# A change to a kernel

A Trainium2 kernel in Tile for eight cores. Each change is traced through the code before it is run; then its result is given, and at the end why.

## The inputs

From the reference program:

~~~python
kernel_name = 'mk_xattn_ffn_d1_seqx_r4_e16a37'
~~~

The reference program's inputs, by name, type and shape, before any split over the cores:

~~~text
x: bfloat16 [128, 128, 256]
ctx_1024: bfloat16 [128, 128, 256]
L0_xattn_wq_w: bfloat16 [256, 256]
L0_xattn_wq_b: bfloat16 [256]
L0_xattn_wk_w: bfloat16 [256, 256]
L0_xattn_wk_b: bfloat16 [256]
L0_xattn_wv_w: bfloat16 [256, 256]
L0_xattn_wv_b: bfloat16 [256]
L0_xattn_wo_w: bfloat16 [256, 256]
L0_xattn_wo_b: bfloat16 [256]
L0_ffn_Wg: bfloat16 [8, 256]
L0_ffn_ln_scale: bfloat16 [8, 256]
L0_ffn_ln_bias: bfloat16 [8, 256]
L0_ffn_W1: bfloat16 [8, 256, 64]
L0_ffn_b1: bfloat16 [8, 64]
L0_ffn_W2: bfloat16 [8, 64, 256]
L0_ffn_b2: bfloat16 [8, 256]
~~~

## The kernel

This version passes the check below.

~~~python
from concourse import mybir
from concourse.bass import MemoryType
from concourse.libnrt import PhysicalAddress, get_dma_mask_from_physical, logical_to_physical_core_id
BF = mybir.dt.bfloat16
F32 = mybir.dt.float32
EN = mybir.EngineType
ALU = mybir.AluOpType
ACTF = mybir.ActivationFunctionType
AX = mybir.AxisListType
C8 = ("core_a", "core_b", "hbm")
EPS = 1e-5
BIG = 1e30
PRE = "L0_xattn_"
FF = "L0_ffn_"
def input_shard_spec():
    return {"x": (C8, None, None), "ctx_1024": (C8, None, None)}
def kernel(tc, ins, outs):
    nc = tc.nc
    out = outs[0]
    x_d, c_d = ins["x"], ins["ctx_1024"]
    V, S, T, G = nc.vector, nc.scalar, nc.tensor, nc.gpsimd
    NG, GB = 4, 4
    NB = NG * GB
    from contextlib import ExitStack
    with ExitStack() as es:
        cp = es.enter_context(tc.sbuf_pool(name="const", bufs=1))
        wp = es.enter_context(tc.sbuf_pool(name="work", bufs=2))
        ps = es.enter_context(tc.tile_pool(name="psS", bufs=1, space=MemoryType.PSUM))
        po_p = es.enter_context(tc.tile_pool(name="psO", bufs=1, space=MemoryType.PSUM))
        pm = es.enter_context(tc.tile_pool(name="psM", bufs=3, space=MemoryType.PSUM))
        def mm_tile(shape, dt=F32):
            return pm.tile(shape, dt, tag="M", name="pm")
        xg, cg = [None] * NG, [None] * NG
        def load(g):
            cg[g] = cp.tile([128, GB, 256], BF, name=f"c{g}")
            xg[g] = cp.tile([128, GB, 256], BF, name=f"x{g}")
            nc.sync.dma_start(out=xg[g][:], in_=x_d[GB * g : GB * g + GB].rearrange("b t d -> t b d"))
            nc.sync.dma_start(out=cg[g][:], in_=c_d[GB * g : GB * g + GB].rearrange("b t d -> t b d"))
        load(0)
        wnat = {}
        for nme in ("wk", "wq", "wv", "wo"):
            w = cp.tile([128, 2, 256], BF, name=nme + "_n")
            nc.scalar.dma_start(out=w[:], in_=ins[f"{PRE}{nme}_w"].rearrange("(k p) d -> p k d", p=128))
            wnat[nme] = w
        w1n = cp.tile([128, 2, 8, 64], BF, name="w1n")
        w2n = cp.tile([128, 4, 256], BF, name="w2n")
        sA = cp.tile([128, 256], BF, name="sA")
        sB = cp.tile([128, 256], BF, name="sB")
        b2p = cp.tile([128, 256], BF, name="b2p")
        G.memset(sA[:], 0.0)
        G.memset(sB[:], 0.0)
        G.memset(b2p[:], 0.0)
        bqc = cp.tile([128, 2], BF, name="bqc")
        bvc = cp.tile([128, 2], BF, name="bvc")
        bor = cp.tile([1, 256], BF, name="bor")
        b1r = cp.tile([1, 512], BF, name="b1r")
        nc.scalar.dma_start(out=bqc[:], in_=ins[PRE + "wq_b"].rearrange("(k p) -> p k", p=128))
        load(1)
        load(2)
        load(3)
        nc.sync.dma_start(out=bvc[:], in_=ins[PRE + "wv_b"].rearrange("(k p) -> p k", p=128))
        nc.sync.dma_start(out=bor[:], in_=ins[PRE + "wo_b"].rearrange("(o d) -> o d", o=1))
        for k in range(2):
            nc.sync.dma_start(out=w1n[:, k], in_=ins[FF + "W1"][:, 128 * k : 128 * k + 128, :].rearrange("e p h -> p e h"))
        nc.sync.dma_start(out=w2n[:], in_=ins[FF + "W2"].rearrange("e h d -> (e h) d").rearrange("(k p) d -> p k d", p=128))
        for j in range(4):
            nc.sync.dma_start(out=sA[32 * j : 32 * j + 8, :], in_=ins[FF + "ln_bias"][:, :])
        nc.sync.dma_start(out=sB[0:8, :], in_=ins[FF + "ln_scale"][:, :])
        nc.sync.dma_start(out=sB[32:40, :], in_=ins[FF + "Wg"][:, :])
        nc.sync.dma_start(out=b2p[0:8, :], in_=ins[FF + "b2"][:, :])
        nc.sync.dma_start(out=b1r[:], in_=ins[FF + "b1"].rearrange("(o e) h -> o (e h)", o=1))
        ident = cp.tile([128, 128], BF, name="ident")
        G.memset(ident[:], 0.0)
        G.affine_select(out=ident[:], in_=ident[:], pattern=[[-1, 128]], compare_op=ALU.not_equal,
                        fill=1.0, base=0, channel_multiplier=1)
        mhalf = cp.tile([128, GB], F32, name="mhalf")
        G.memset(mhalf[:], -0.5)
        bot = cp.tile([128, 1], F32, name="bot")
        for j in range(4):
            G.memset(bot[32 * j : 32 * j + 32, :], 1.0)
            G.memset(bot[32 * j : 32 * j + 16, :], 0.0)
        desc = cp.tile([128, GB, 8], F32, name="desc")
        G.iota(desc[:], pattern=[[0, GB], [-1, 8]], base=8, channel_multiplier=0,
               allow_small_or_imprecise_dtypes=True)
        onesr = cp.tile([1, 128], BF, name="onesr")
        G.memset(onesr[:], 1.0)
        selr = cp.tile([1, 128], BF, name="selr")
        G.memset(selr[:], 0.0)
        G.memset(selr[:].rearrange("o (j e) -> o j e", j=4)[:, :, 0:8], 1.0)
        mskw = cp.tile([128, 512], F32, name="mskw")
        G.memset(mskw[:], 0.0)
        for j in range(4):
            sl = mskw[32 * j : 32 * j + 32, :].rearrange("p (e h) -> p e h", e=8)
            G.affine_select(out=sl, in_=sl, pattern=[[-1, 8], [0, 64]], compare_op=ALU.not_equal,
                            fill=BIG, base=-8, channel_multiplier=1)
        va = [cp.tile([128, GB, 16, 17], BF, name=f"va{i}") for i in range(2)]
        for t in va:
            G.memset(t[:, :, :, 16:17], 1.0)
        ohx = [cp.tile([128, GB, 4, 32], BF, name=f"ohx{i}") for i in range(2)]
        for t in ohx:
            G.memset(t[:], 0.0)
        def wT(nme, eng):
            pt = mm_tile([128, 2, 256], BF)
            for m in range(2):
                for k in range(2):
                    T.transpose(pt[:, m, k * 128 : (k + 1) * 128], wnat[nme][:, k, m * 128 : (m + 1) * 128], ident[:])
            w = cp.tile([128, 2, 256], BF, name=nme + "T")
            (S.copy if eng is S else V.tensor_copy)(out=w[:], in_=pt[:])
            return w
        def trans(src, dst, k, eng):
            pt = mm_tile([128, 2, 512], BF)
            for kk in range(2):
                for b in range(GB):
                    T.transpose(pt[:, kk, b * 128 : (b + 1) * 128], src[:, b, kk * 128 : (kk + 1) * 128], ident[:])
                if kk == 0:
                    yield
            (S.copy if eng is S else V.tensor_copy)(out=dst[:], in_=pt[:])
            yield
        def normalize(src, double, dst, eng):
            st = wp.tile([128, GB, 6], F32, name="st")
            mv = wp.tile([128, GB, 2], F32, name="mv")
            rs = wp.tile([128, GB], F32, name="rs")
            for b in range(GB):
                V.bn_stats(out=st[:, b, :], in_=src[:, b, :])
            for b in range(GB):
                V.bn_aggr(out=mv[:, b, :], in_=st[:, b, :])
            s1, s2 = (1.0 + EPS, EPS * EPS) if double else (1.0, EPS)
            G.tensor_scalar(out=rs[:], in0=mv[:, :, 1], scalar1=s1, scalar2=s2, op0=ALU.mult, op1=ALU.add)
            G.tensor_tensor(out=rs[:], in0=rs[:], in1=mhalf[:], op=ALU.pow)
            for b in range(GB):
                eng.tensor_scalar(out=dst[:, b, :], in0=src[:, b, :], scalar1=mv[:, b, 0:1], scalar2=rs[:, b : b + 1],
                                  op0=ALU.subtract, op1=ALU.mult)
        wts = {}
        qT, qo, kT, xres, cTs, xTs, xns = {}, {}, {}, {}, {}, {}, {}
        bqf = cp.tile([128, 2], F32, name="bqf")
        V.tensor_copy(out=bqf[:], in_=bqc[:])
        def A_pre(g):
            xns[g] = wp.tile([128, GB, 256], BF, name="xn")
            normalize(xg[g], False, xns[g], V)
        def A(g):
            cT = wp.tile([128, 2, 512], BF, name="cT")
            yield from trans(cg[g], cT, 0, S if g else V)
            if g == 0:
                wts["wk"] = wT("wk", S)
                yield
            kT[g] = wp.tile([128, 2, 512], BF, name="kT")
            for m in range(2):
                pk = mm_tile([128, 512])
                for k in range(2):
                    T.matmul(pk[:], lhsT=wts["wk"][:, k, m * 128 : (m + 1) * 128], rhs=cT[:, k, :], start=k == 0, stop=k == 1)
                S.copy(out=kT[g][:, m, :], in_=pk[:])
                yield
            if g == 0:
                wts["wq"] = wT("wq", S)
                yield
            xT = wp.tile([128, 2, 512], BF, name="xT")
            yield from trans(xns[g], xT, 0, V)
            qT[g] = wp.tile([128, 2, 512], BF, name="qT")
            qo[g] = wp.tile([128, 2, 512], BF, name="qo")
            for m in range(2):
                pq = mm_tile([128, 512])
                for k in range(2):
                    T.matmul(pq[:], lhsT=wts["wq"][:, k, m * 128 : (m + 1) * 128], rhs=xT[:, k, :], start=k == 0, stop=k == 1)
                V.tensor_scalar(out=qT[g][:, m, :], in0=pq[:], scalar1=bqf[:, m : m + 1], scalar2=None, op0=ALU.add)
                V.tensor_scalar(out=qo[g][:, m, :], in0=qT[g][:, m, :], scalar1=bot[:], scalar2=None, op0=ALU.mult)
                yield
            if g == 0:
                wts["wv"] = wT("wv", S)
                yield
            vt = va[g % 2]
            for b2 in range(GB // 2):
                pv = mm_tile([128, 2, 256])
                for i in range(2):
                    b = 2 * b2 + i
                    for k in range(2):
                        T.matmul(pv[:, i, :], lhsT=cT[:, k, b * 128 : (b + 1) * 128], rhs=wts["wv"][:, k, :], start=k == 0, stop=k == 1)
                S.copy(out=vt[:, 2 * b2 : 2 * b2 + 2, :, 0:16], in_=pv[:].rearrange("p b (h d) -> p b h d", h=16))
                yield
        bo = cp.tile([128, 256], F32, name="bo")
        def prep_o():
            wts["wo"] = wT("wo", S)
            bvb = cp.tile([128, 2, 128], BF, name="bvb")
            G.tensor_copy(out=bvb[:], in_=bvc[:].unsqueeze(2).to_broadcast([128, 2, 128]))
            pb = mm_tile([128, 256])
            for k in range(2):
                T.matmul(pb[:], lhsT=bvb[:, k, :], rhs=wts["wo"][:, k, :], start=k == 0, stop=False)
            T.matmul(pb[:], lhsT=onesr[:], rhs=bor[:], start=False, stop=True)
            S.copy(out=bo[:], in_=pb[:])
            yield
        lnT = cp.tile([128, 2, 2, 128], BF, name="lnT")
        w1s = cp.tile([128, 2, 8, 64], BF, name="w1s")
        em = cp.tile([128, 512], BF, name="em")
        def prep_f():
            pt = mm_tile([128, 2, 2, 128], BF)
            for k in range(2):
                T.transpose(pt[:, 0, k, :], sA[:, k * 128 : (k + 1) * 128], ident[:])
                T.transpose(pt[:, 1, k, :], sB[:, k * 128 : (k + 1) * 128], ident[:])
            S.copy(out=lnT[:], in_=pt[:])
            yield
            for k in range(2):
                G.tensor_tensor(out=w1s[:, k], in0=w1n[:, k], in1=lnT[:, 1, k, 0:8].unsqueeze(2).to_broadcast([128, 8, 64]), op=ALU.mult)
            pr = mm_tile([128, 512])
            for k in range(2):
                T.matmul(pr[:], lhsT=lnT[:, 0, k, :], rhs=w1n[:, k].rearrange("p e h -> p (e h)"), start=k == 0, stop=False)
            T.matmul(pr[:], lhsT=selr[:], rhs=b1r[:], start=False, stop=True)
            V.tensor_tensor(out=em[:], in0=pr[:], in1=mskw[:], op=ALU.add)
            yield
        def mkres(g):
            xres[g] = wp.tile([128, GB, 256], F32, name="xres")
            G.tensor_tensor(out=xres[g][:], in0=xg[g][:], in1=bo[:].unsqueeze(1).to_broadcast([128, GB, 256]), op=ALU.add)
        rec = cp.tile([128, NB, 16], F32, name="rec")
        x1, ans, pts, pos = {}, {}, {}, {}
        exps, gelus = {}, {}
        def scores(n):
            g, b = divmod(n, GB)
            bs = slice(b * 128, (b + 1) * 128)
            sp = [ps.tile([128, 2, 4, 128], F32, tag=f"S{hx}", name="sp") for hx in range(2)]
            for m in range(2):
                for p in range(2):
                    for j in range(4):
                        r = slice(32 * j, 32 * j + (32 if p else 16))
                        q = qo[g] if p else qT[g]
                        T.matmul(sp[j // 2][:, j % 2, 2 * m + p, :], lhsT=kT[g][r, m, bs], rhs=q[r, m, bs], start=True, stop=True,
                                 tile_position=(32 * j, 0))
            pts[n] = []
            for hx in range(2):
                pt = wp.tile([128, 2, 4, 128], BF, name=f"pt{hx}")
                e = S.activation(out=pt[:], in_=sp[hx][:], func=ACTF.Exp, scale=0.25)
                exps.setdefault(g, []).append(e)
                pts[n].append(pt)
        def av(n, hx):
            g, b = divmod(n, GB)
            if hx == 0:
                pos[n] = po_p.tile([128, 16, 17], F32, tag="O", name="po")
            for si in range(2):
                for mp in range(4):
                    h = (mp // 2) * 8 + 2 * (2 * hx + si) + mp % 2
                    T.matmul(pos[n][:, h, :], lhsT=pts[n][hx][:, si, mp, :], rhs=va[g % 2][:, b, h, :], start=True, stop=True)
            if hx == 1:
                if b == 0:
                    ans[g] = wp.tile([128, GB, 256], BF, name="an")
                rb = rec[:, n, :]
                V.reciprocal(out=rb, in_=pos[n][:, :, 16])
                V.tensor_tensor(out=ans[g][:, b, :].rearrange("p (h d) -> p h d", h=16), in0=pos[n][:, :, 0:16],
                                in1=rb.unsqueeze(2).to_broadcast([128, 16, 16]), op=ALU.mult)
        hTs, oTs, obs, hids = {}, {}, {}, {}
        def W(g):
            anT = wp.tile([128, 2, 512], BF, name="anT")
            yield from trans(ans[g], anT, 0, V)
            x1[g] = wp.tile([128, GB, 256], BF, name="x1", bufs=4)
            for b2 in range(GB // 2):
                pw = mm_tile([128, 2, 256])
                for i in range(2):
                    b = 2 * b2 + i
                    for k in range(2):
                        T.matmul(pw[:, i, :], lhsT=anT[:, k, b * 128 : (b + 1) * 128], rhs=wts["wo"][:, k, :], start=k == 0, stop=k == 1)
                V.tensor_tensor(out=x1[g][:, 2 * b2 : 2 * b2 + 2, :], in0=pw[:], in1=xres[g][:, 2 * b2 : 2 * b2 + 2, :], op=ALU.add)
                yield
            xh = wp.tile([128, GB, 256], BF, name="xh")
            normalize(x1[g], True, xh, V)
            yield
            yield
            hT = hTs[g] = wp.tile([128, 2, 512], BF, name="hT", bufs=3)
            yield from trans(xh, hT, 0, V)
            pl = mm_tile([128, GB, 8])
            for b in range(GB):
                for k in range(2):
                    T.matmul(pl[:, b, :], lhsT=hT[:, k, b * 128 : (b + 1) * 128], rhs=lnT[:, 1, k, 32:40], start=k == 0, stop=k == 1)
            mx = wp.tile([128, GB], F32, name="mx")
            eq = wp.tile([128, GB, 8], F32, name="eq")
            V.tensor_reduce(out=mx[:], in_=pl[:], axis=AX.X, op=ALU.max)
            V.tensor_tensor(out=eq[:], in0=pl[:], in1=mx[:].unsqueeze(2).to_broadcast([128, GB, 8]), op=ALU.is_ge)
            V.tensor_tensor(out=eq[:], in0=eq[:], in1=desc[:], op=ALU.mult)
            V.tensor_reduce(out=mx[:], in_=eq[:], axis=AX.X, op=ALU.max)
            oh = wp.tile([128, GB, 8], F32, name="oh")
            V.tensor_tensor(out=oh[:], in0=eq[:], in1=mx[:].unsqueeze(2).to_broadcast([128, GB, 8]), op=ALU.is_equal)
            ox = ohx[g % 2]
            V.tensor_copy(out=ox[:, :, :, 0:8], in_=oh[:].unsqueeze(2).to_broadcast([128, GB, 4, 8]))
            V.tensor_scalar(out=ox[:, :, :, 8:16], in0=ox[:, :, :, 0:8], scalar1=-1.0, scalar2=None, op0=ALU.add)
            yield
            yield
            po = mm_tile([128, 512], BF)
            for b in range(GB):
                T.transpose(po[:, b * 128 : (b + 1) * 128], ox[:, b].rearrange("p j e -> p (j e)"), ident[:])
            oT = oTs[g] = wp.tile([128, 512], BF, name="oT", bufs=3)
            V.tensor_copy(out=oT[:], in_=po[:])
            yield
        def F1(g):
            hid = hids[g] = wp.tile([128, 4, 512], BF, name="hid")
            ph = [ps.tile([128, 2, 512], F32, tag=f"S{i}", name="ph") for i in range(2)]
            gelus[g] = []
            for mt in range(4):
                r = slice(32 * mt, 32 * mt + 32)
                T.matmul(ph[mt // 2][:, mt % 2, :], lhsT=em[r, mt * 128 : (mt + 1) * 128], rhs=oTs[g][r, :], start=True, stop=False, tile_position=(32 * mt, 0))
            for mt in range(4):
                for k in range(2):
                    T.matmul(ph[mt // 2][:, mt % 2, :], lhsT=w1s[:, k].rearrange("p e h -> p (e h)")[:, mt * 128 : (mt + 1) * 128], rhs=hTs[g][:, k, :], start=False, stop=k == 1)
                if mt % 2:
                    ge = S.activation(out=hid[:, mt - 1 : mt + 1, :], in_=ph[mt // 2][:], func=ACTF.Gelu)
                    gelus[g].append(ge)
                yield
        def F2(g):
            ob = wp.tile([128, GB, 256], BF, name="ob", bufs=4)
            obs[g] = ob
            for b2 in range(GB // 2):
                pf = mm_tile([128, 2, 256])
                for i in range(2):
                    b = 2 * b2 + i
                    bs = slice(b * 128, (b + 1) * 128)
                    T.matmul(pf[:, i, :], lhsT=oTs[g][:, bs], rhs=b2p[:], start=True, stop=False)
                    for kt in range(4):
                        T.matmul(pf[:, i, :], lhsT=hids[g][:, kt, bs], rhs=w2n[:, kt, :], start=False, stop=kt == 3)
                    yield
                V.tensor_tensor(out=ob[:, 2 * b2 : 2 * b2 + 2, :], in0=pf[:], in1=x1[g][:, 2 * b2 : 2 * b2 + 2, :], op=ALU.add)
            send(g)
        big = cp.tile([128, 7, NB, 256], BF, name="big")
        es.enter_context(nc.named_scope("main"))
        cc = es.enter_context(tc.collective(replica_groups=[list(range(8))], shared_outs=[big[:]], sems=NG))
        def send(g):
            gs = slice(GB * g, GB * g + GB)
            for arm in tc.SwitchCoreId([EN.Pool, EN.SP]):
                r = arm.logical % 8
                base = arm.logical - r
                if r == 0:
                    tot = 0
                    for rr in range(1, 8):
                        pp = logical_to_physical_core_id(base + rr, arm.node_id_4, trn_type="TRN2")
                        tot += bin(get_dma_mask_from_physical(pp, arm.pa.phys)).count("1")
                    if g == 0:
                        cc.wait_entry_barrier(synchronizes=[big[:]])
                    nc.sync.dma_start(out=out[gs].rearrange("b t d -> t b d"), in_=obs[g][:])
                    cc.wait_inc(cc.sems[g], tot, acquire=[big[:, :, gs, :]])
                    for rr in range(1, 8):
                        o = NB * rr + GB * g
                        nc.sync.dma_start(out=out[o : o + GB].rearrange("b t d -> t b d"), in_=big[:, rr - 1, gs, :])
                else:
                    tp = logical_to_physical_core_id(base, arm.node_id_4, trn_type="TRN2")
                    pa = PhysicalAddress.from_phys(tp, node_id=arm.node_id_4)
                    cc.remote_dma(big[:, r - 1, gs, :], obs[g][:], remote_sem=cc.sems[g], pid=pa.pnc, routing_id=pa.rid,
                                  dma_engine_mask=get_dma_mask_from_physical(arm.pa.phys, tp))
        def after(a, b):
            tc.add_manual_dep(a.ins, b.ins.name,
                              mybir.DependencyInfo(mybir.DependencyClass.NoSync, mybir.DependencyReason.DATA), reason="table order")
        def run(*gens):
            for gen in gens:
                for _ in gen:
                    pass
        def chain(*gens):
            for gen in gens:
                yield from gen
        def steps(ns, filler, per):
            def take(k):
                for _ in range(k):
                    if next(filler, "end") == "end":
                        return
            for n in ns:
                scores(n)
                if n:
                    av(n - 1, 1)
                take(per)
                av(n, 0)
                take(per)
            for _ in filler:
                pass
        def last_av(n):
            av(n, 1)
            yield
        A_pre(0)
        run(A(0), prep_o())
        A_pre(1)
        mkres(0)
        steps(range(0, 4), chain(A(1), prep_f()), 2)
        A_pre(2)
        mkres(1)
        A_pre(3)
        steps(range(4, 8), chain(A(2), W(0)), 3)
        mkres(2)
        steps(range(8, 12), chain(W(1), A(3)), 3)
        mkres(3)
        run(F1(0), F1(1))
        after(gelus[0][0], exps[2][-1])
        steps(range(12, 16), chain(F2(0), F2(1), W(2)), 3)
        after(exps[3][0], gelus[1][-1])
        run(last_av(15))
        run(F1(2), W(3), F2(2), F1(3), F2(3))
        after(gelus[2][0], exps[3][-1])
~~~

## The check

Each version is built for the chip and then run in the instruction-level simulator with its race detector on. The run must end, and the outputs must be finite and agree with the reference within bounds. A version can fail by a data race, a semaphore race, a deadlock, NaN or inf, wrong values, a read of memory that it has not written, or a refusal by the build. The simulator fills memory that was never written with NaN and refuses most reads of bytes that still belong to an earlier tile. Tile gives a tile its slot at its first write; tiles of one tag take their slots in the order in which the code first writes them, while other ready work may be reordered; a deadlock over slots is found when the kernel is built.

## Change 1, to the kernel above

~~~diff
--- before.py
+++ after.py
@@ -19,7 +19,8 @@
     out = outs[0]
     x_d, c_d = ins["x"], ins["ctx_1024"]
     V, S, T, G = nc.vector, nc.scalar, nc.tensor, nc.gpsimd
-    NG, GB = 4, 4
+    NG, GB = 8, 2
+    GT = GB * 128
     NB = NG * GB
     from contextlib import ExitStack
     with ExitStack() as es:
@@ -37,6 +38,13 @@
             nc.sync.dma_start(out=xg[g][:], in_=x_d[GB * g : GB * g + GB].rearrange("b t d -> t b d"))
             nc.sync.dma_start(out=cg[g][:], in_=c_d[GB * g : GB * g + GB].rearrange("b t d -> t b d"))
         load(0)
+        ident = cp.tile([128, 128], BF, name="ident")
+        G.memset(ident[:], 0.0)
+        G.affine_select(out=ident[:], in_=ident[:], pattern=[[-1, 128]], compare_op=ALU.not_equal,
+                        fill=1.0, base=0, channel_multiplier=1)
+        warm = cp.tile([1, 2], F32, name="warm")
+        G.memset(warm[:], 0.0)
+        S.activation(out=warm[:, 1:2], in_=warm[:, 0:1], func=ACTF.Exp)
         wnat = {}
         for nme in ("wk", "wq", "wv", "wo"):
             w = cp.tile([128, 2, 256], BF, name=nme + "_n")
@@ -47,32 +55,30 @@
         sA = cp.tile([128, 256], BF, name="sA")
         sB = cp.tile([128, 256], BF, name="sB")
         b2p = cp.tile([128, 256], BF, name="b2p")
-        G.memset(sA[:], 0.0)
-        G.memset(sB[:], 0.0)
-        G.memset(b2p[:], 0.0)
         bqc = cp.tile([128, 2], BF, name="bqc")
         bvc = cp.tile([128, 2], BF, name="bvc")
         bor = cp.tile([1, 256], BF, name="bor")
         b1r = cp.tile([1, 512], BF, name="b1r")
-        nc.scalar.dma_start(out=bqc[:], in_=ins[PRE + "wq_b"].rearrange("(k p) -> p k", p=128))
+        nc.sync.dma_start(out=bqc[:], in_=ins[PRE + "wq_b"].rearrange("(k p) -> p k", p=128))
         load(1)
-        load(2)
-        load(3)
         nc.sync.dma_start(out=bvc[:], in_=ins[PRE + "wv_b"].rearrange("(k p) -> p k", p=128))
         nc.sync.dma_start(out=bor[:], in_=ins[PRE + "wo_b"].rearrange("(o d) -> o d", o=1))
+        load(2)
         for k in range(2):
             nc.sync.dma_start(out=w1n[:, k], in_=ins[FF + "W1"][:, 128 * k : 128 * k + 128, :].rearrange("e p h -> p e h"))
-        nc.sync.dma_start(out=w2n[:], in_=ins[FF + "W2"].rearrange("e h d -> (e h) d").rearrange("(k p) d -> p k d", p=128))
+        G.memset(sA[:], 0.0)
+        G.memset(sB[:], 0.0)
+        G.memset(b2p[:], 0.0)
         for j in range(4):
             nc.sync.dma_start(out=sA[32 * j : 32 * j + 8, :], in_=ins[FF + "ln_bias"][:, :])
         nc.sync.dma_start(out=sB[0:8, :], in_=ins[FF + "ln_scale"][:, :])
         nc.sync.dma_start(out=sB[32:40, :], in_=ins[FF + "Wg"][:, :])
         nc.sync.dma_start(out=b2p[0:8, :], in_=ins[FF + "b2"][:, :])
         nc.sync.dma_start(out=b1r[:], in_=ins[FF + "b1"].rearrange("(o e) h -> o (e h)", o=1))
-        ident = cp.tile([128, 128], BF, name="ident")
-        G.memset(ident[:], 0.0)
-        G.affine_select(out=ident[:], in_=ident[:], pattern=[[-1, 128]], compare_op=ALU.not_equal,
-                        fill=1.0, base=0, channel_multiplier=1)
+        load(3)
+        nc.sync.dma_start(out=w2n[:], in_=ins[FF + "W2"].rearrange("e h d -> (e h) d").rearrange("(k p) d -> p k d", p=128))
+        for g in range(4, NG):
+            load(g)
         mhalf = cp.tile([128, GB], F32, name="mhalf")
         G.memset(mhalf[:], -0.5)
         bot = cp.tile([128, 1], F32, name="bot")
@@ -93,10 +99,10 @@
             sl = mskw[32 * j : 32 * j + 32, :].rearrange("p (e h) -> p e h", e=8)
             G.affine_select(out=sl, in_=sl, pattern=[[-1, 8], [0, 64]], compare_op=ALU.not_equal,
                             fill=BIG, base=-8, channel_multiplier=1)
-        va = [cp.tile([128, GB, 16, 17], BF, name=f"va{i}") for i in range(2)]
+        va = [cp.tile([128, GB, 16, 17], BF, name=f"va{i}") for i in range(3)]
         for t in va:
             G.memset(t[:, :, :, 16:17], 1.0)
-        ohx = [cp.tile([128, GB, 4, 32], BF, name=f"ohx{i}") for i in range(2)]
+        ohx = [cp.tile([128, GB, 4, 32], BF, name=f"ohx{i}") for i in range(3)]
         for t in ohx:
             G.memset(t[:], 0.0)
         def wT(nme, eng):
@@ -108,7 +114,7 @@
             (S.copy if eng is S else V.tensor_copy)(out=w[:], in_=pt[:])
             return w
         def trans(src, dst, k, eng):
-            pt = mm_tile([128, 2, 512], BF)
+            pt = mm_tile([128, 2, GT], BF)
             for kk in range(2):
                 for b in range(GB):
                     T.transpose(pt[:, kk, b * 128 : (b + 1) * 128], src[:, b, kk * 128 : (kk + 1) * 128], ident[:])
@@ -138,36 +144,36 @@
             xns[g] = wp.tile([128, GB, 256], BF, name="xn")
             normalize(xg[g], False, xns[g], V)
         def A(g):
-            cT = wp.tile([128, 2, 512], BF, name="cT")
+            cT = wp.tile([128, 2, GT], BF, name="cT")
             yield from trans(cg[g], cT, 0, S if g else V)
             if g == 0:
                 wts["wk"] = wT("wk", S)
                 yield
-            kT[g] = wp.tile([128, 2, 512], BF, name="kT")
+            kT[g] = wp.tile([128, 2, GT], BF, name="kT", bufs=3)
+            pk = mm_tile([128, 2, GT])
             for m in range(2):
-                pk = mm_tile([128, 512])
                 for k in range(2):
-                    T.matmul(pk[:], lhsT=wts["wk"][:, k, m * 128 : (m + 1) * 128], rhs=cT[:, k, :], start=k == 0, stop=k == 1)
-                S.copy(out=kT[g][:, m, :], in_=pk[:])
-                yield
+                    T.matmul(pk[:, m], lhsT=wts["wk"][:, k, m * 128 : (m + 1) * 128], rhs=cT[:, k, :], start=k == 0, stop=k == 1)
+            S.copy(out=kT[g][:], in_=pk[:])
+            yield
             if g == 0:
                 wts["wq"] = wT("wq", S)
                 yield
-            xT = wp.tile([128, 2, 512], BF, name="xT")
+            xT = wp.tile([128, 2, GT], BF, name="xT")
             yield from trans(xns[g], xT, 0, V)
-            qT[g] = wp.tile([128, 2, 512], BF, name="qT")
-            qo[g] = wp.tile([128, 2, 512], BF, name="qo")
+            qT[g] = wp.tile([128, 2, GT], BF, name="qT", bufs=3)
+            qo[g] = wp.tile([128, 2, GT], BF, name="qo", bufs=3)
+            pq = mm_tile([128, 2, GT])
             for m in range(2):
-                pq = mm_tile([128, 512])
                 for k in range(2):
-                    T.matmul(pq[:], lhsT=wts["wq"][:, k, m * 128 : (m + 1) * 128], rhs=xT[:, k, :], start=k == 0, stop=k == 1)
-                V.tensor_scalar(out=qT[g][:, m, :], in0=pq[:], scalar1=bqf[:, m : m + 1], scalar2=None, op0=ALU.add)
-                V.tensor_scalar(out=qo[g][:, m, :], in0=qT[g][:, m, :], scalar1=bot[:], scalar2=None, op0=ALU.mult)
-                yield
+                    T.matmul(pq[:, m], lhsT=wts["wq"][:, k, m * 128 : (m + 1) * 128], rhs=xT[:, k, :], start=k == 0, stop=k == 1)
+            V.tensor_tensor(out=qT[g][:], in0=pq[:], in1=bqf[:].unsqueeze(2).to_broadcast([128, 2, GT]), op=ALU.add)
+            V.tensor_scalar(out=qo[g][:], in0=qT[g][:], scalar1=bot[:], scalar2=None, op0=ALU.mult)
+            yield
             if g == 0:
                 wts["wv"] = wT("wv", S)
                 yield
-            vt = va[g % 2]
+            vt = va[g % 3]
             for b2 in range(GB // 2):
                 pv = mm_tile([128, 2, 256])
                 for i in range(2):
@@ -206,7 +212,7 @@
             V.tensor_tensor(out=em[:], in0=pr[:], in1=mskw[:], op=ALU.add)
             yield
         def mkres(g):
-            xres[g] = wp.tile([128, GB, 256], F32, name="xres")
+            xres[g] = wp.tile([128, GB, 256], F32, name="xres", bufs=3)
             G.tensor_tensor(out=xres[g][:], in0=xg[g][:], in1=bo[:].unsqueeze(1).to_broadcast([128, GB, 256]), op=ALU.add)
         rec = cp.tile([128, NB, 16], F32, name="rec")
         x1, ans, pts, pos = {}, {}, {}, {}
@@ -235,7 +241,7 @@
             for si in range(2):
                 for mp in range(4):
                     h = (mp // 2) * 8 + 2 * (2 * hx + si) + mp % 2
-                    T.matmul(pos[n][:, h, :], lhsT=pts[n][hx][:, si, mp, :], rhs=va[g % 2][:, b, h, :], start=True, stop=True)
+                    T.matmul(pos[n][:, h, :], lhsT=pts[n][hx][:, si, mp, :], rhs=va[g % 3][:, b, h, :], start=True, stop=True)
             if hx == 1:
                 if b == 0:
                     ans[g] = wp.tile([128, GB, 256], BF, name="an")
@@ -245,9 +251,9 @@
                                 in1=rb.unsqueeze(2).to_broadcast([128, 16, 16]), op=ALU.mult)
         hTs, oTs, obs, hids = {}, {}, {}, {}
         def W(g):
-            anT = wp.tile([128, 2, 512], BF, name="anT")
+            anT = wp.tile([128, 2, GT], BF, name="anT")
             yield from trans(ans[g], anT, 0, V)
-            x1[g] = wp.tile([128, GB, 256], BF, name="x1", bufs=4)
+            x1[g] = wp.tile([128, GB, 256], BF, name="x1", bufs=8)
             for b2 in range(GB // 2):
                 pw = mm_tile([128, 2, 256])
                 for i in range(2):
@@ -260,7 +266,7 @@
             normalize(x1[g], True, xh, V)
             yield
             yield
-            hT = hTs[g] = wp.tile([128, 2, 512], BF, name="hT", bufs=3)
+            hT = hTs[g] = wp.tile([128, 2, GT], BF, name="hT", bufs=6)
             yield from trans(xh, hT, 0, V)
             pl = mm_tile([128, GB, 8])
             for b in range(GB):
@@ -274,33 +280,32 @@
             V.tensor_reduce(out=mx[:], in_=eq[:], axis=AX.X, op=ALU.max)
             oh = wp.tile([128, GB, 8], F32, name="oh")
             V.tensor_tensor(out=oh[:], in0=eq[:], in1=mx[:].unsqueeze(2).to_broadcast([128, GB, 8]), op=ALU.is_equal)
-            ox = ohx[g % 2]
+            ox = ohx[g % 3]
             V.tensor_copy(out=ox[:, :, :, 0:8], in_=oh[:].unsqueeze(2).to_broadcast([128, GB, 4, 8]))
             V.tensor_scalar(out=ox[:, :, :, 8:16], in0=ox[:, :, :, 0:8], scalar1=-1.0, scalar2=None, op0=ALU.add)
             yield
             yield
-            po = mm_tile([128, 512], BF)
+            po = mm_tile([128, GT], BF)
             for b in range(GB):
                 T.transpose(po[:, b * 128 : (b + 1) * 128], ox[:, b].rearrange("p j e -> p (j e)"), ident[:])
-            oT = oTs[g] = wp.tile([128, 512], BF, name="oT", bufs=3)
+            oT = oTs[g] = wp.tile([128, GT], BF, name="oT", bufs=6)
             V.tensor_copy(out=oT[:], in_=po[:])
             yield
         def F1(g):
-            hid = hids[g] = wp.tile([128, 4, 512], BF, name="hid")
-            ph = [ps.tile([128, 2, 512], F32, tag=f"S{i}", name="ph") for i in range(2)]
+            hid = hids[g] = wp.tile([128, 4, GT], BF, name="hid", bufs=3)
+            ph = ps.tile([128, 4, GT], F32, tag=f"S{g % 2}", name="ph")
             gelus[g] = []
             for mt in range(4):
                 r = slice(32 * mt, 32 * mt + 32)
-                T.matmul(ph[mt // 2][:, mt % 2, :], lhsT=em[r, mt * 128 : (mt + 1) * 128], rhs=oTs[g][r, :], start=True, stop=False, tile_position=(32 * mt, 0))
-            for mt in range(4):
+                T.matmul(ph[:, mt, :], lhsT=em[r, mt * 128 : (mt + 1) * 128], rhs=oTs[g][r, :], start=True, stop=False, tile_position=(32 * mt, 0))
                 for k in range(2):
-                    T.matmul(ph[mt // 2][:, mt % 2, :], lhsT=w1s[:, k].rearrange("p e h -> p (e h)")[:, mt * 128 : (mt + 1) * 128], rhs=hTs[g][:, k, :], start=False, stop=k == 1)
-                if mt % 2:
-                    ge = S.activation(out=hid[:, mt - 1 : mt + 1, :], in_=ph[mt // 2][:], func=ACTF.Gelu)
-                    gelus[g].append(ge)
-                yield
+                    T.matmul(ph[:, mt, :], lhsT=w1s[:, k].rearrange("p e h -> p (e h)")[:, mt * 128 : (mt + 1) * 128], rhs=hTs[g][:, k, :], start=False, stop=k == 1)
+                if mt == 1:
+                    yield
+            gelus[g].append(S.activation(out=hid[:], in_=ph[:], func=ACTF.Gelu))
+            yield
         def F2(g):
-            ob = wp.tile([128, GB, 256], BF, name="ob", bufs=4)
+            ob = wp.tile([128, GB, 256], BF, name="ob", bufs=8)
             obs[g] = ob
             for b2 in range(GB // 2):
                 pf = mm_tile([128, 2, 256])
@@ -348,6 +353,14 @@
         def chain(*gens):
             for gen in gens:
                 yield from gen
+        def mix(*gens):
+            gens = list(gens)
+            while gens:
+                for gen in list(gens):
+                    if next(gen, "end") == "end":
+                        gens.remove(gen)
+                    else:
+                        yield
         def steps(ns, filler, per):
             def take(k):
                 for _ in range(k):
@@ -365,22 +378,28 @@
         def last_av(n):
             av(n, 1)
             yield
+        def grp(g, *gens, per=4):
+            if g + 2 < NG:
+                A_pre(g + 2)
+            if g + 1 < NG:
+                mkres(g + 1)
+            parts = [A(g + 1)] if g + 1 < NG else []
+            steps(range(GB * g, GB * g + GB), mix(*parts, *gens), per)
         A_pre(0)
         run(A(0), prep_o())
         A_pre(1)
         mkres(0)
-        steps(range(0, 4), chain(A(1), prep_f()), 2)
-        A_pre(2)
-        mkres(1)
-        A_pre(3)
-        steps(range(4, 8), chain(A(2), W(0)), 3)
-        mkres(2)
-        steps(range(8, 12), chain(W(1), A(3)), 3)
-        mkres(3)
-        run(F1(0), F1(1))
-        after(gelus[0][0], exps[2][-1])
-        steps(range(12, 16), chain(F2(0), F2(1), W(2)), 3)
-        after(exps[3][0], gelus[1][-1])
+        grp(0, prep_f())
+        for g in range(1, 5):
+            grp(g, W(g - 1))
+        run(mix(chain(F1(0), F1(1)), W(4)))
+        run(mix(chain(F1(2), F1(3)), chain(F2(0), F2(1))))
+        after(gelus[0][0], exps[4][-1])
+        grp(5, chain(F2(2), F2(3)))
+        grp(6, W(5))
+        grp(7, W(6))
+        after(exps[5][0], gelus[3][-1])
         run(last_av(15))
-        run(F1(2), W(3), F2(2), F1(3), F2(3))
-        after(gelus[2][0], exps[3][-1])
+        run(mix(chain(F1(4), F1(5), F2(4), F1(6), F2(5), F2(6)), W(7)))
+        run(F1(7), F2(7))
+        after(gelus[4][0], exps[7][-1])
~~~

### Trace

1. The diff, hunk by hunk.
 - `NG, GB = 8, 2`, `GT = GB * 128`: 8 groups of 2 batches, NB stays 16. Collective semaphores go from 4 to 8, and every GB-shaped tile halves.
 - `ident` moves up. A new `warm` [1,2] tile gets a memset and an Exp.
 - The `sA`/`sB`/`b2p` memsets and several loads move; `bqc` moves to the sync queue; loads 4..7 are added.
 - `va` and `ohx` go from 2 to 3 tiles, indexed by `g % 3`.
 - `trans`, `cT`, `xT`, `anT`, `oT`, `hT` and `hid` shrink to GT. `kT`, `qT`, `qo`, `xres` and `hid` get bufs=3; `hT` and `oT` get 6; `x1` and `ob` get 8.
 - `A`: `pk` and `pq` become one [128,2,256] F32 bank each. The bias is added by a broadcast `tensor_tensor`.
 - `F1`: one `ph` [128,4,256] F32 (two banks), tag `S{g % 2}`, loops merged, one Gelu.
 - New `mix` and `grp`; a new main schedule and new `after` calls.

2. Moved loads. `G.memset(sA[:], 0.0)` still precedes `nc.sync.dma_start(out=sA[32 * j : ...` in code, so Tile orders the overlapping writes. `bqc` is loaded before `V.tensor_copy(out=bqf[:], in_=bqc[:])`. For g = 4..7, `load(g)` fills `xg` and `cg` before `A_pre` or `A` reads them. `warm[:, 0:1]` is written by the memset of the whole tile before Exp reads it, and column 1 is read by nobody. Closed.

3. `pk`: 2*256*4 = 2048 bytes, one bank. Does the second group's start spoil the first? For m=0 both k matmuls are issued, then m=1 starts. The Trainium skill's PSUM page says that a starting matmul clears the bank's bits and not its data. Group m=0 is already complete and is only read by `S.copy` afterwards. `pq` has the same order. The `tensor_tensor` has one PSUM input and `bqf` in SBUF as a [128,2,256] broadcast, which is legal by the one-PSUM-input limit. Channel m gets `bqf[:, m]`, as before. Closed.

4. `F1`: `ph` is 4*256*4 = 4096 bytes, two banks, with mt 0 and 1 in the first. In code, mt=0 runs em (start), w1s k=0, then k=1; only then does mt=1 run em with start. No group is open when the bits are cleared. Could row tiles 0 and 32 write one bank together? Two full-height w1s matmuls stand between them, and the TensorE page has MATMULs starting and completing in program order. The em write and the following full-height write to that bank are likewise issued in order; the skill's measured row-tile collision is for two tiles of one tiling mode. No failure is established here.

5. PSUM slots of tag M, 3 of them. `trans` holds `pt` across one yield and `F2` holds `pf` across two. `mix` runs at most two generators that hold such a tile: A with W, or A with F2, or the last chain with W(7). At most two are live in code order, so no cycle. For `S0`/`S1`, F1(0) takes S0 after scores(9), whose Exp readers are already in code; F1(1) takes S1; F1(2) takes S0 after the Gelu of F1(0). Closed.

6. SBUF slots of the deeper tags.
 - `xres`, 3: at grp(g), g-1 awaits `W(g - 1)`, g is waiting and `mkres(g + 1)` writes the third. grp(4) has 3, 4, 5. W(4) then reads 4, so grp(5) has 5, 6 and grp(6) has 5, 6, 7.
 - `xn`, 2: `A_pre(g + 2)` is written with g+1 live, while xn g ended in A(g). Two fit.
 - `hid`, 3: hid0 and hid1, then hid2. The Gelu writing hid3 comes in round 4 of the mix, while F2(0) read hid0 for the last time in round 2. Fits.
 - `hT` and `oT`, 6: W(0)..W(4) make at most five live; later 4..7 make four.
 - `va`: grp(g) touches g-1 (the pending half), g and g+1, which are distinct mod 3.
Closed. Total SBUF does not grow: halved tiles more than offset the added buffers.

7. Manual order. `after(gelus[0][0], exps[4][-1])` has the Gelu come after Exp of n=9, created earlier in code. `after(exps[5][0], gelus[3][-1])` has F1(3) traced before grp(5). `after(gelus[4][0], exps[7][-1])` is of the same form. All three agree with code order, so no cycle comes from these edges.

8. Producers of `ans` against `W`. In `steps`, each n runs `scores(n)`, `av(n - 1, 1)`, a take, `av(n, 0)`, a take. So the second half of n is traced only at n+1, and `ans[g][:, b, :]` is written only inside `if hx == 1:`. First trip: grp(1, W(0)) at n=2 runs scores(2), then av(1,1), which writes `ans[0][:, 1, :]`, then the take that starts W(0). Good. A middle trip, grp(4, W(3)): n=8 runs av(7,1), completing `ans[3]`, before W(3). Good.

9. Is `ans[4]` complete for `run(mix(chain(F1(0), F1(1)), W(4)))`? Group 4 is n = 8, 9. Within grp(4), n=9 runs scores(9), then av(8,1), which creates `ans[4]` and writes `[:, 0, :]`; then av(9,0), which writes only `pos[9]`. grp(4) ends there. `av(9, 1)`, the only writer of `ans[4][:, 1, :]`, is traced at n=10, inside `grp(5, chain(F2(2), F2(3)))`, two lines after W(4).

10. Does anything trace av(9,1) earlier? `last_av` is called only with 15, and `steps` drains only its filler. So W(4)'s `trans(ans[4], anT, 0, V)` transposes `src[:, b, ...]` for b = 0 and 1 with b=1 not yet written in code. Tile's dependencies follow code order: the later write becomes a write after this read, so it cannot supply the data. `last_av(15)` shows the contrast: it stands before W(7).

11. What do those bytes hold? Tag `an` has 2 slots from `bufs=2`. `ans[0]`, `ans[2]` and `ans[4]` follow each other through reused slots, and `ans[3]` is still live for part of the time. The slot was given to `ans[4]` at its b=0 write, so its second half last held an earlier `ans` tile's data. The simulator refuses most reads of bytes that still belong to an earlier tile.

12. Remaining places. W(5) in grp(6) follows av(11,1) at n=12; W(6) in grp(7) follows av(13,1) at n=14; W(7) follows `last_av(15)`. `send` runs for g = 0..7 in order, with `cc.sems[g]` of 8. `mix` removes finished generators from the list while iterating a copy, which is sound.

13. Weighing. The one fault established is the transpose in W(4) reading `ans[4][:, 1, :]` before av(9,1). It is certain on every schedule, because the reader comes before the only writer in code. It would give wrong values if let through, or the stale slot is refused at the read. Forecast: a read of bytes still belonging to an earlier tile.

Verdict before the run: it reads memory that it has not written, or goes out of bounds (chance of passing: 3 in 100).

### Result

The version failed with a data race.

~~~text
concourse.bass_interp.WorkerRaceCondition: Worker process crashed during simulation: 1 (exit code 1), 2 (exit code 1), 3 (exit code 1), 4 (exit code 1), 5 (exit code 1), 6 (exit code 1), 7 (exit code 1), 8 (exit code 1)
Worker 1 raised bass_rust.PsumBankConflict: PSUM bank conflict (core 0): PE WRITE(ph_1217) and the earlier PE WRITE(ph_1217) both use PSUM bank 0, partitions 0-31, and nothing orders them: the earlier instruction is PE instruction #986 and engine PE is only synchronized with PE instructions through #984. PSUM collision: two Tensor Engine matmuls from different row tiles (stationary operands at SBUF partitions 0 and 32, tiling mode 32x128) write the same PSUM bank quadrant (partitions 0-127 and 0-127) without ordering. The PE array runs different row tiles of one tiling mode concurrently; on tr [cut]
Prior Instruction I-1218 :  PE Matmult wait:S[Activation_88]>=40 out=[dt.float32@ph_1217_set:[[1024, 128], [1, 256]]] in=[dt.bfloat16@oT_656_set:[[256, 32], [1, 256]], dt.bfloat16@em_232_set:[[512, 32], [1, 128]]] start_tensor_calc=True stop_tensor_calc=False tile_size=(32, 128) tile_position=(0, 0) ldweights=False  layer=timed_kernel/main
Current Instruction I-1221 :  PE Matmult out=[dt.float32@ph_1217_set+256:[[1024, 128], [1, 256]]] in=[dt.bfloat16@oT_656_set+8192:[[256, 32], [1, 256]], dt.bfloat16@em_232_set+16512:[[512, 32], [1, 128]]] start_tensor_calc=True stop_tensor_calc=False tile_size=(32, 128) tile_position=(32, 0) ldweights=False  layer=timed_kernel/main
Prior Instruction Traceback:
File "kernel.py", line 395, in kernel
run(mix(chain(F1(0), F1(1)), W(4)))
File "kernel.py", line 351, in run
for _ in gen:
File "kernel.py", line 360, in mix
if next(gen, "end") == "end":
~~~

## Trying a fix

PE I-1218 (#986, row tile 0) and I-1221 (row tile 32) both write `ph_1217`, bank 0, unordered; the message is cut at "on tr". The change packs `ph` as `[128, 4, GT]`: 1024 bytes per `mt`, two to a 2048-byte bank, while `r = slice(32 * mt, ...)` still moves the row tile. The full-height writes between them did not satisfy the detector. Each bank of `ph` needs one row tile, or a wait or an explicit drain between two. `em` and `oT` hold equal copies in all four 32-row blocks, so rows 0-31 serve every `mt` and keep the packed tile. `scores` gives each `j` its own bank. Separately, steps 9 and 10 hold: `W(4)` reads `ans[4][:, 1, :]` before `av(9, 1)`, traced at n=10. It can move into `grp(5)`, whose first take follows that write.

~~~diff
--- before.py
+++ after.py
@@ -297,6 +297,6 @@
             gelus[g] = []
             for mt in range(4):
-                r = slice(32 * mt, 32 * mt + 32)
-                T.matmul(ph[:, mt, :], lhsT=em[r, mt * 128 : (mt + 1) * 128], rhs=oTs[g][r, :], start=True, stop=False, tile_position=(32 * mt, 0))
+                r = slice(0, 32)
+                T.matmul(ph[:, mt, :], lhsT=em[r, mt * 128 : (mt + 1) * 128], rhs=oTs[g][r, :], start=True, stop=False, tile_position=(0, 0))
                 for k in range(2):
                     T.matmul(ph[:, mt, :], lhsT=w1s[:, k].rearrange("p e h -> p (e h)")[:, mt * 128 : (mt + 1) * 128], rhs=hTs[g][:, k, :], start=False, stop=k == 1)
@@ -393,8 +393,8 @@
         for g in range(1, 5):
             grp(g, W(g - 1))
-        run(mix(chain(F1(0), F1(1)), W(4)))
+        run(F1(0), F1(1))
         run(mix(chain(F1(2), F1(3)), chain(F2(0), F2(1))))
         after(gelus[0][0], exps[4][-1])
-        grp(5, chain(F2(2), F2(3)))
+        grp(5, chain(F2(2), F2(3), W(4)))
         grp(6, W(5))
         grp(7, W(6))
~~~

All row-tiled writes of `ph` now use row tile 0, and its values are unchanged because the blocks are copies. `W(4)` follows `av(9, 1)` and ends before `ans[6]` is written. `xres` 4, 5 and 6 fill three slots; `A(6)` and the chain hold at most two M tiles. The risk is a pairing of full-height and row-tiled writes that the detector also rejects, or another hidden fault in the new schedule. Passing is likelier than not. Chance of passing: 83 in 100.

The patched version passed the check.

The run confirms that the patched version passes; it was not run on a chip. The patch cures both faults, though no run tested the row-tile hunk or the `W(4)` move alone. It gives up the mix of `W(4)` with `F1(0)` and `F1(1)`, and the distinct row tiles for the `em` matmuls. The copies in rows 32 to 127 of `em` are now unread and could go.

## Why change 1 failed

The rule is in the message and on the Trainium skill's PSUM page: different row tiles of one tiling mode may not write one bank at once, and software must order them. Before the change, `ph[mt // 2][:, mt % 2, :]` gave each row tile 512*4 = 2048 bytes, its own bank.

The second fault has its own rule: Tile takes its dependencies from code order, so a read traced before its only writer cannot get the data. Before the change, each `W(g)` ran after the `av(n, 1)` of its group's last n.

Chip harm from the first fault is unclear. The PSUM page measured such collisions, and the TensorE page says matmuls complete in order while row tiles overlap. Neither settles the case with full-height matmuls between.

The trace in hindsight. Step 4 went wrong. It asked the right question, then closed on "Two full-height w1s matmuls stand between them" and "the skill's measured row-tile collision is for two tiles of one tiling mode". Both `em` writes are tiles of one mode, 32 by 128. Nothing showed that issue order, or a matmul of another mode, orders them. The 1024-byte stride against a 2 KiB bank, beside the old one-bank-per-tile layout, was visible in the diff.

Steps 9 to 11 found a second fault. By the code it stands, but the run stopped on the race, so the forecast refusal was never tested. Step 9 miscounts one thing: `grp(5, ...)` stands three lines after W(4), not two. In `mix`, F1(0) traces both conflicting writes before W(4) takes its first step. With step 4 closed, step 13 counted only the read, and so its forecast of the failure was wrong.

To carry over. When a change makes matmuls from different row tiles of one tiling mode write the same quadrant of one 2 KiB PSUM bank, do not count queue order as ordering between them; full-height matmuls between them did not satisfy the checker. A smaller PSUM tile is one way to get there.
